# A change to a kernel

A Trainium2 kernel in raw Bass. Each change is traced through the code before it is run; then its result is given, and at the end why.

## The inputs

From the reference program:

~~~python
kernel_name = 'mk_vit_tower_cls_d1_tok_img768_r4_ca2e52'
~~~

The reference program's inputs, by name, type and shape:

~~~text
x: float32 [16, 3, 128, 128]
cls_tok: float32 [1, 1, 192]
L0_tok_pl_w: float32 [192, 3, 16, 16]
L0_tok_pl_b: float32 [192]
L0_tok_pl_dw: float32 [192, 1, 3, 3]
L0_tok_pl_pw: float32 [192, 192, 1, 1]
L0_tok_pl_pwb: float32 [192]
L0_tok_pg_w1: float32 [192, 768, 1, 1]
L0_tok_pg_b1: float32 [192]
L0_tok_pg_dw: float32 [192, 1, 3, 3]
L0_tok_pg_pw: float32 [192, 192, 1, 1]
L0_tok_pg_pwb: float32 [192]
L0_tok_pg_w2: float32 [192, 192, 1, 1]
L0_tok_pg_b2: float32 [192]
L0_tok_alpha: float32 [1, 192, 1, 1]
L0_tok_f1_dw: float32 [192, 1, 3, 3]
L0_tok_f1_pw: float32 [192, 192, 1, 1]
L0_tok_f1_pwb: float32 [192]
L0_tok_f2_dw: float32 [192, 1, 3, 3]
L0_tok_f2_pw: float32 [192, 192, 1, 1]
L0_tok_f2_pwb: float32 [192]
L0_tok_f3_dw: float32 [192, 1, 3, 3]
L0_tok_f3_pw: float32 [192, 192, 1, 1]
L0_tok_f3_pwb: float32 [192]
L0_tok_ln_g: float32 [192]
L0_tok_ln_b: float32 [192]
L0_tok_cls: float32 [1, 1, 192]
L0_attn_gamma: float32 [192]
L0_attn_beta: float32 [192]
L0_attn_w_qkv: float32 [2304, 192]
L0_attn_w_out: float32 [192, 768]
L0_attn_b_out: float32 [192]
L0_attn_sparsity: float32 []
L0_ffn_router_w: float32 [8, 192]
L0_ffn_Wg: float32 [8, 768, 192]
L0_ffn_Wu: float32 [8, 768, 192]
L0_ffn_Wd: float32 [8, 192, 768]
~~~

## The kernel

This version passes the check below. Parts that the changes do not touch are left out, as marked.

~~~python
from contextlib import ExitStack
import concourse.bass as bass
from concourse import mybir
F32 = mybir.dt.float32
F32R = mybir.dt.float32r
BF16 = mybir.dt.bfloat16
I32 = mybir.dt.int32
U32 = mybir.dt.uint32
ALU = mybir.AluOpType
ACT = mybir.ActivationFunctionType
AX = mybir.AxisListType
B, C, IMG, PATCH = 16, 3, 128, 16
G = IMG // PATCH
S = G * G
D = 192
HD = D // 2
NP_ = B * S
NT = NP_ + 2 * B
BH = B // 2
HALF = NP_ // 2
KC = C * PATCH * PATCH // 128
HEADS, DH = 12, 64
INNER = HEADS * DH
KEYS = S + 2
TT = 9
E, HID = 8, 4 * D
HC = HID // 128
EPS = 1e-5
PASSES = 5
ROWS = [128] * 8 + [NT - NP_]
ACT_TILES = (7, 5)
EARLY = 6
DVE_ROWS = 6
FREE0, FREE1 = 16512, 229344
PL_B, PL_PWB, PG_B1, PG_PWB, PG_B2, ALPHA, F1_PWB, F2_PWB = range(8)
# ... lines 36 to 47 stand in the diff
            for k in shape[1:]:
                n *= k
            n *= 2 if dt == BF16 else 4
            at = (plan[zone] + 31) // 32 * 32
            plan[zone] = at + n
            assert plan[zone] <= FREE1, (name, plan[zone])
            return nc.alloc_sbuf_tensor_at(name, list(shape), dt, offset=at)
        def sem(name):
            return ctx.enter_context(nc.semaphore(name))
        def due(v):
            return not (isinstance(v, int) and v <= 0)
        plan["kept"] = FREE0
        ident = place("kept", "ident", [128, 128], F32)
        ones = place("kept", "ones", [128, 128], F32)
# ... lines 62 to 74 left out
        wsum = place("kept", "wsum", [128, 2, 96], F32)
        wabs = place("kept", "wabs", [128, 2], F32)
        wscale = place("kept", "wscale", [128, 8], F32)
        qrank = place("kept", "qrank", [128, 7], F32)
        thr = place("kept", "thr", [128, TT], I32)
# ... lines 80 to 96 left out
        top8 = place("kept", "top8", [128, TT, 8], F32)
        idx8 = place("kept", "idx8", [128, TT, 8], U32)
        idxf = place("kept", "idxf", [128, TT, 2], F32)
# ... lines 100 to 106 stand in the diff
        patch = place("tok", "patch", [128, KC, NP_], F32)
        plw_sb = place("tok", "plw_sb", [128, KC, D], F32)
        wf_sb = place("tok", "wf_sb", [128, KC, D], F32)
        w1_sb = place("tok", "w1_sb", [128, 2, C * D], F32)
        haar_sb = place("tok", "haar_sb", [128, 2, 256], F32)
        padA = place("tok", "padA", [HD, 2, 2, G + 2, G + 2, BH], F32)
        padB = place("tok", "padB", [HD, 2, 2, G + 2, G + 2, BH], F32)
        dwA = place("tok", "dwA", [HD, 2, NP_], F32)
        dwB = place("tok", "dwB", [HD, 2, NP_], F32)
        loc = place("tok", "loc", [HD, 2, NP_], F32)
        g2 = place("tok", "g2", [HD, 2, NP_], F32)
# ... lines 118 to 141 stand in the diff
        OH = place("out", "OH", [128, HC, NT], F32R)
        OL = place("out", "OL", [128, HC, NT], F32R)
        assert plan["out"] <= plan["att"] - TT * INNER * 4
        O_AT = plan["att"] - TT * INNER * 4
        plan["moe"] = W0
# ... lines 147 to 166 left out
        PS = ctx.enter_context(nc.psum_tensor("PS", [128, 8, 512], F32))
        l_fold, l_plw, l_vecs, l_dws, l_pws = (sem(n) for n in ("l_fold", "l_plw", "l_vecs", "l_dws", "l_pws"))
        l_patch = [[sem(f"l_patch{h}{k}") for k in range(KC // 2)] for h in range(2)]
        l_wqkv, l_wout, l_ident, l_rows, l_cls, l_small = (
            sem(n) for n in ("l_wqkv", "l_wout", "l_ident", "l_rows", "l_cls", "l_small"))
        l_o = [sem(f"l_o{t}") for t in range(TT)]
        l_exp = sem("l_exp")
        pads_zero, h8_zero = sem("pads_zero"), sem("h8_zero")
        fold_done, fold_copied = sem("fold_done"), sem("fold_copied")
        tanh_done, gate_done = sem("tanh_done"), sem("gate_done")
        job_done, job_copied = sem("job_done"), sem("job_copied")
        tap_done, product_done, sum_done, mix_done = (sem(n) for n in ("tap_done", "product_done", "sum_done", "mix_done"))
        wsum_ready, wmean_ready, wmean_read = sem("wsum_ready"), sem("wmean_ready"), sem("wmean_read")
        dve_done = sem("dve_done")
        var_ready, std_ready = sem("var_ready"), sem("std_ready")
        abs_in, abs_done = sem("abs_in"), sem("abs_done")
        asum_set, far_ready, far_summed, below_done = (sem(n) for n in ("asum_set", "far_ready", "far_summed", "below_done"))
        lev_ready, signs_done = [sem("lev_ready0"), sem("lev_ready1")], [sem("signs_done0"), sem("signs_done1")]
# ... lines 185 to 195 stand in the diff
        x6_ready, xfT_done, xfh_done, xfl_done = (sem(n) for n in ("x6_ready", "xfT_done", "xfh_done", "xfl_done"))
        logits_done, diff_ready, exp2_done = sem("logits_done"), sem("diff_ready"), sem("exp2_done")
        router_split, lgT_done, lgT_copied, logits_read = (
            sem(n) for n in ("router_split", "lgT_done", "lgT_copied", "logits_read"))
        half_added = sem("half_added")
        w_hi, w_lo = sem("w_hi"), sem("w_lo")
        gu_done, silu_done, hp_done, hh_done, hl_done = (
            sem(n) for n in ("gu_done", "silu_done", "hp_done", "hh_done", "hl_done"))
        down_done, down_added = sem("down_done"), sem("down_added")
        stored = sem("stored")
        block = ctx.enter_context(nc.Block())
        JOBS = [("loc", 0), ("loc", 1), ("g", 0), (PW_PL, 0), ("g", 1), (PW_PG, 0), (PW_G2, 0), (PW_PL, 1), (PW_PG, 1),
# ... lines 208 to 227 left out
        def slot(h):
            return h % 2 * (HEADS // 2) + h // 2
        def patch_rows(b):
# ... lines 231 to 236 stand in the diff
        @block.sync
        def _(sp):
            sp.dma_start(haar_sb[:], haar).then_inc(l_fold, 16)
            sp.dma_start(w1_sb[:], w1t).then_inc(l_fold, 16)
            sp.dma_start(plw_sb[:], plw).then_inc(l_plw, 16)
            for h in range(2):
                for k in range(0, KC, 2):
                    c = slice(h * HALF, (h + 1) * HALF)
                    sp.dma_start(patch[:, k:k + 2, c], patches[:, k:k + 2, c]).then_inc(l_patch[h][k // 2], 16)
            def store_o(b, r):
                sp.wait_ge(o_ready, b + 1)
# ... lines 248 to 257 stand in the diff
                    sp.dma_start(O[0:ROWS[t], t, :], o_scr[t * 128:t * 128 + ROWS[t], :]).then_inc(l_o[t], 16)
            def load_expert(e):
                if due(3 * e):
                    sp.wait_ge(w_lo, 3 * e)
                sp.dma_start(raw_a[:], wgu_d[bass.ts(e, 1), 0:128, :].rearrange("e p n -> (e p) n")).then_inc(l_exp, 16)
                for half in range(2):
                    sp.dma_start(raw_b[64 * half:64 * half + 64, :],
                                 wgu_d[bass.ts(e, 1), 128:D, :].rearrange("e p n -> (e p) n")).then_inc(l_exp, 16)
                sp.dma_start(raw_d[:], wd_d[bass.ts(e, 1)].rearrange("e p c n -> (e p) c n")).then_inc(l_exp, 16)
# ... lines 267 to 278 left out
        def _(pool):
# ... lines 280 to 287 left out
            for half in range(2):
                pool.dma_start(router[64 * half:64 * half + 64, 1, :], router_d[128:D, :]).then_inc(l_small, 16)
# ... lines 290 to 292 left out
            for n in range(10):
                for tap in range(1, 9):
                    pool.wait_ge(product_done, 18 * n + 2 * tap + 2)
                    if due(8 * n + tap - 1):
                        pool.wait_ge(sum_done, 8 * n + tap - 1)
# ... lines 298 to 318 stand in the diff
                    if due(TT * (e - 1)):
                        pool.wait_ge(down_done, TT * (e - 1))
                pool.tensor_tensor(Wl[r][:], raw_a[:], Wh[r].bitcast(F32)[:], ALU.subtract).then_inc(w_lo, 1)
                pool.wait_ge(w_lo, 3 * e + 1)
                pool.tensor_tensor(Wm[r][64:128, :], raw_b[64:128, :], Wm[r].bitcast(F32)[64:128, :],
                                   ALU.subtract).then_inc(w_lo, 1)
                pool.wait_ge(w_lo, 3 * e + 2)
                pool.tensor_tensor(Dhl[r][:, :, D:2 * D], raw_d[:], Dhl[r].bitcast(F32)[:, :, 0:D], ALU.subtract).then_inc(w_lo, 1)
            rests(0, 0)
            rests(1, 1)
            with pool.Fori(1, E // 2) as j:
                rests(2 * j, 0)
                rests(2 * j + 1, 1)
        @block.scalar
# ... lines 333 to 339 stand in the diff
            act.activation(gate[:, 0, :], vecs[:, ALPHA, :], ACT.Tanh).then_inc(tanh_done, 1)
            act.wait_ge(fold_done, 1)
            for pc in range(2):
                act.activation(wf_sb[:, pc:pc + 3:2, :],
                               PS[:, 4 + 2 * pc, 0:2 * D].rearrange("p (c d) -> p c d", c=2), ACT.Copy).then_inc(fold_copied, 1)
                act.activation(wf_sb[:, 4 + pc, :], PS[:, 5 + 2 * pc, 0:D], ACT.Copy).then_inc(fold_copied, 1)
            act.wait_ge(pads_zero, 2)
            def copy_job(j):
                kind, h = JOBS[j]
# ... lines 349 to 351 left out
                for m in range(2):
                    ps = PS[0:HD, 2 * (j % 4) + m, :]
# ... lines 354 to 372 left out
            def products_of(n, first=0, last=9):
# ... lines 374 to 379 left out
                for tap in range(first, last):
                    if n and tap:
                        act.wait_ge(sum_done, 8 * (n - 1) + tap)
                    for m in range(2):
                        dst, src, w = tap_args(n, tap, m, DVE_ROWS, G)
                        if tap:
                            dst = products[:, tap - 1, m, :].rearrange("p (y n) -> p y n", y=G - DVE_ROWS)
# ... lines 387 to 396 left out
            def sqrt(n):
                if due(n):
                    act.wait_ge(var_ready, n)
                act.activation(rstd[:, 1, :], rstd[:, 0, :], ACT.Sqrt).then_inc(std_ready, 1)
            for n in range(3):
                sqrt(n + 1)
# ... lines 403 to 409 stand in the diff
                    act.wait_ge(lev_ready[which], p + 1)
                    for t in range(ACT_TILES[which], TT):
                        i = p * (TT - ACT_TILES[which]) + t - ACT_TILES[which]
                        if i >= 2:
                            act.wait_ge(signs_done[which], i - 1)
                        act.activation(act_junk[0:ROWS[t], i % 2, 0:n], mag[0:ROWS[t], t, :], ACT.Sign,
                                       bias=lev[0:ROWS[t], t:t + 1], scale=-1.0,
                                       accum_out=signs[0:ROWS[t], t:t + 1]).then_inc(signs_done[which], 1)
            sign_counts(0, AB, D)
            for n in range(6):
# ... lines 420 to 453 stand in the diff
                    act.wait_ge(l_o[t], 16)
                    act.activation(OA[0:ROWS[t], t, :], O[0:ROWS[t], t, :], ACT.Abs,
                                   accum_out=asum[0:ROWS[t], t:t + 1]).then_inc(abs_done, 1)
# ... lines 457 to 468 stand in the diff
                    if due(TT * (e - 1)):
                        act.wait_ge(down_done, TT * (e - 1))
                act.activation(Wh[r][:], raw_a[:], ACT.Copy).then_inc(w_hi, 1)
                act.activation(Wm[r][:], raw_b[:], ACT.Copy).then_inc(w_hi, 1)
                act.activation(Dhl[r][:, :, 0:D], raw_d[:], ACT.Copy).then_inc(w_hi, 1)
# ... lines 474 to 526 left out
        def _(pe):
            pe.wait_ge(l_fold, 32)
            for pc in range(2):
                for bank, c0, n in ((4 + 2 * pc, 0, 2 * D), (5 + 2 * pc, 2 * D, D)):
                    for k in range(2):
                        mm = pe.matmul(PS[:, bank, 0:n], haar_sb[:, k, 128 * pc:128 * pc + 128],
# ... lines 533 to 535 left out
            for j, (kind, h) in enumerate(JOBS):
# ... lines 537 to 552 left out
                if kind == PW_F3:
                    src = dw_out[DW_F3]
                    for i in range(4):
                        t = 4 * h + i
                        for k in range(2):
                            mm = pe.matmul(PS[:, b0 + i // 2, (i % 2) * D:(i % 2) * D + D],
                                           src[:, k, t * 128:t * 128 + 128], pws[:, PW_F3, k, :],
                                           start=(k == 0), stop=(k == 1))
                elif kind in ("loc", "g"):
                    w = plw_sb if kind == "loc" else wf_sb
                    for k in range(KC):
                        if kind == "loc" and k % 2 == 0:
                            pe.wait_ge(l_patch[h][k // 2], 16)
                        for m in range(2):
                            mm = pe.matmul(PS[0:HD, b0 + m, :], w[:, k, m * HD:m * HD + HD], patch[:, k, c],
                                           start=(k == 0), stop=(k == KC - 1))
                else:
                    src = g2 if kind == PW_G2 else dw_out[pw_of[kind]]
                    for m in range(2):
                        for k in range(2):
                            mm = pe.matmul(PS[0:HD, b0 + m, :], pws[:, kind, k, m * HD:m * HD + HD], src[:, k, c],
                                           start=(k == 0), stop=(k == 1))
                mm.then_inc(job_done, 1)
# ... lines 576 to 582 stand in the diff
                pe.matmul(PS[:, 0, 0:1], ones[:], far[:], start=True, stop=True).then_inc(far_summed, 1)
            sum_far(0)
            pe.wait_ge(l_ident, 16)
# ... lines 586 to 627 stand in the diff
                    pe.wait_ge(pT_copied, b)
                for h in range(HEADS):
                    tr = pe.transpose(PS[0:KEYS, 4 + h // 6, (h % 6) * KEYS:(h % 6 + 1) * KEYS], p_sb[r][:, h, :],
                                      ident[0:KEYS, 0:KEYS])
# ... lines 632 to 661 stand in the diff
                pe.wait_ge(masked2, t + 1)
                if due(t - 2):
                    pe.wait_ge(ol_done, t - 2)
                for c in range(HC):
                    tr = pe.transpose(PS[:, 2 * (t % 3) + c // 3, (c % 3) * 128:(c % 3) * 128 + ROWS[t]],
                                      O[0:ROWS[t], t, 128 * c:128 * c + 128], ident[0:ROWS[t], 0:ROWS[t]])
                tr.then_inc(oT_done, 1)
            def project(t):
# ... lines 670 to 673 left out
                for c in range(HC):
                    for x in (OH, OL):
                        mm = pe.matmul(PS[0:ROWS[t], 6 + t % 2, 0:D], x[:, c, t * 128:t * 128 + ROWS[t]], Tout[:, c, :],
# ... lines 677 to 686 left out
            for t in range(TT):
                if due(t - 3):
                    pe.wait_ge(xfl_done, t - 3)
                for c in range(2):
                    tr = pe.transpose(PS[:, t % 4, 128 * c:128 * c + ROWS[t]], X6[0:ROWS[t], t, 128 * c:128 * c + 128],
# ... lines 692 to 696 left out
            for n in range(3):
                cs = slice(352 * n, 352 * n + 352)
                ps = PS[0:E, 5 + n, 0:352]
# ... lines 700 to 704 left out
            def turn_logits():
                pe.wait_ge(lgT_copied, 3)
                for t in range(TT):
                    tr = pe.transpose(PS[0:ROWS[t], 6, E * t:E * t + E], lgT[:, t * 128:t * 128 + ROWS[t]], ident[0:E, 0:E])
                tr.then_inc(logits_done, 1)
            def gate_up(e2, k):
                r, n = k // 3, k % 3
                cs, w = moe_columns(n), BLOCKS[n][2]
# ... lines 713 to 715 left out
                for m in range(HC):
# ... lines 717 to 722 left out
                    for side in range(2):
                        c0 = side * HID + 128 * m
                        ps = PS[:, 2 * (i % 3) + side, 0:w]
# ... lines 726 to 729 left out
                        mm = pe.matmul(ps, Wm[r][0:64, c0:c0 + 128], XFl[0:64, 1, cs], start=False, stop=True)
                    mm.then_inc(gu_done, 1)
            def down(e2, k):
# ... lines 733 to 738 left out
                for i in range(3):
# ... lines 740 to 744 left out
                    cs = slice(128 * i, 128 * i + ROWS[t])
                    ps = PS[0:ROWS[t], 6 + d % 2, 0:2 * D]
                    for m in range(HC):
                        both = (ps, hH[k % 2][:, m, cs], Dhl[r][:, m, :])
                        rest = (ps[:, 0:D], hL[k % 2][:, m, cs], Dhl[r][:, m, 0:D])
                        for n_, mm_ in enumerate((both, rest) if m < HC - 1 else (rest, both)):
                            mm = pe.matmul(*mm_, start=(m == 0 and n_ == 0), stop=(m == HC - 1 and n_ == 1))
# ... lines 752 to 764 left out
        def _(dve):
            count = [0]
            def link(*steps):
                for ins in steps:
                    count[0] += 1
                    ins.then_inc(dve_done, 1)
                dve.wait_ge(dve_done, count[0])
# ... lines 772 to 781 stand in the diff
            dve.tensor_reduce(wabs[:, 1:2], wsum[:, 1, 0:24], AX.X, ALU.add).then_inc(wsum_ready, 1)
            dve.wait_ge(tanh_done, 1)
            dve.tensor_scalar(gate[:, 1, :], gate[:, 0, :], 1.0, 0.5, ALU.add, ALU.mult).then_inc(gate_done, 1)
            dve.wait_ge(gate_done, 1)
            dve.tensor_scalar(gate[:, 2, :], gate[:, 1, :], -1.0, 1.0, ALU.mult, ALU.add).then_inc(gate_done, 1)
            dve.tensor_tensor(gate[:, 3, :], gate[:, 1, :], vecs[:, PG_B2, :], ALU.mult).then_inc(gate_done, 1)
            dve.wait_ge(wmean_ready, 1)
            dve.tensor_scalar(wscale[:, 0:1], PS[:, 7, 0:1], 1.0 / (3 * INNER * D), None, ALU.mult).then_inc(wmean_read, 1)
            dve.tensor_scalar(wscale[:, 1:2], PS[:, 7, 1:2], 1.0 / (INNER * D), None, ALU.mult).then_inc(wmean_read, 1)
            dve.wait_ge(wmean_read, 2)
            link(dve.tensor_scalar(wscale[:, 2:4], wscale[:, 0:2], 1e-8, 0.5, ALU.add, ALU.mult))
            link(dve.scalar_tensor_tensor(wscale[:, 4:5], wscale[:, 0:1], wscale[:, 0:1], wscale[:, 0:1],
                                          ALU.mult, ALU.bypass))
            link(dve.tensor_scalar(wscale[:, 4:5], wscale[:, 4:5], float(DH) ** -0.5, None, ALU.mult))
# ... lines 796 to 803 stand in the diff
            link(dve.scalar_tensor_tensor(Tout[:].rearrange("p c n -> p (c n)"), flat, wscale[:, 3:4],
                                          neg1[:, 0:HC * D], ALU.is_gt, ALU.subtract))
            dve.wait_ge(l_dws, 16)
            def depthwise(n):
                for tap in range(9):
                    for m in range(2):
                        if due(18 * n + 2 * tap + m - 1):
                            dve.wait_ge(tap_done, 18 * n + 2 * tap + m - 1)
                        dst, src, w = tap_args(n, tap, m, 0, DVE_ROWS)
                        if tap == 0:
                            dve.tensor_scalar(dst, src, w, None, ALU.mult).then_inc(tap_done, 1)
# ... lines 815 to 831 left out
            def row(n, k):
                return rows[:, n, :].unsqueeze(1).to_broadcast([128, k, D])
# ... lines 834 to 863 left out
            norm(H, H, 8)
            link(dve.tensor_tensor(H[:, 0:8, :], H[:, 0:8, :], row(LN_G, 8), ALU.mult))
            link(dve.tensor_tensor(H[:, 0:8, :], H[:, 0:8, :], row(LN_B, 8), ALU.add))
# ... lines 867 to 874 stand in the diff
            dve.tensor_tensor(router_l[:], router[:, 0, :], router_h.bitcast(F32)[:, 0, :], ALU.subtract).then_inc(router_split, 1)
            dve.tensor_tensor(router_h[64:128, 1, :], router[64:128, 1, :], router_h.bitcast(F32)[64:128, 1, :],
                              ALU.subtract).then_inc(router_split, 1)
            for k, n in ((1, D), (2, INNER)):
# ... lines 879 to 905 left out
            def select(which, mag, n, k, start, slope):
# ... lines 907 to 958 left out
                link(dve.tensor_reduce(thr.bitcast(F32)[:], pick[:], AX.X, ALU.min))
                dve.wait_ge(far_summed, which + 1)
                link(dve.tensor_copy(far_i[0:1, :], PS[0:1, 0, 0:1]))
                left = dve.value_load(far_i[0:1, 0:1], min_val=0, max_val=NT)
                with dve.If(left > 0):
# ... lines 964 to 997 stand in the diff
                if due(b):
                    dve.wait_ge(exp_done, b)
                dve.tensor_tensor(s_sb[:].rearrange("p (k h) n -> p k h n", k=2), sc,
                                  m.unsqueeze(3).to_broadcast([KEYS, 2, 6, KEYS]), ALU.subtract).then_inc(shifted, 1)
            def normalize(b, r):
                dve.wait_ge(pv_done, b + 1)
                pv = PS[0:KEYS, 6:8, 0:6 * (DH + 1)].rearrange("p k (h d) -> p k h d", h=6)
                rc = mx[:, 1, :].rearrange("p (k h) -> p k h", k=2)
                dve.reciprocal(rc.unsqueeze(3), pv[:, :, :, DH:DH + 1]).then_inc(recip_done, 1)
                dve.wait_ge(recip_done, b + 1)
                if not (isinstance(b, int) and b < 2):
                    if due(16 * b - 16 * r):
                        dve.wait_ge(o_stored[r], 16 * b - 16 * r)
                dve.tensor_tensor(o_b[r][:].rearrange("p (k h) d -> p k h d", k=2), pv[:, :, :, 0:DH],
# ... lines 1012 to 1030 stand in the diff
            select(1, OA, INNER, 2, 1.74, 0.489)
            for t in range(TT):
                p = ROWS[t]
                dve.scalar_tensor_tensor(O[0:p, t, :], OA[0:p, t, :], thr.bitcast(F32)[0:p, t:t + 1], O[0:p, t, :],
                                         ALU.is_ge, ALU.mult).then_inc(masked2, 1)
            def rest_o(t):
                dve.wait_ge(oh_done, t + 1)
                cs = slice(t * 128, t * 128 + ROWS[t])
# ... lines 1039 to 1055 left out
            for t in range(TT):
                dve.wait_ge(xfh_done, t + 1)
                cs = slice(t * 128, t * 128 + ROWS[t])
# ... lines 1059 to 1137 left out
def kernel(**inputs):
# ... lines 1139 to 1142 left out
    tok = {k[7:]: v for k, v in a.items() if k.startswith("L0_tok_")}
# ... lines 1144 to 1151 left out
    arrays = {
# ... lines 1153 to 1156 left out
        "haar": c(haar_matrix(np).astype(np.float32).reshape(2, 128, 256).transpose(1, 0, 2)),
        "ident": np.eye(128, dtype=np.float32),
        "vecs": c(vecs.reshape(8, 2, HD).transpose(2, 0, 1)),
        "dws": c(dws.reshape(2, HD, 5, 9).transpose(1, 0, 2, 3)),
# ... lines 1161 to 1167 stand in the diff
        "wgu": c(wgu),
        "wd": c(a["L0_ffn_Wd"].transpose(0, 2, 1).reshape(E, HC, 128, D).transpose(0, 2, 1, 3)),
    }
# ... lines 1171 to 1176 left out
~~~

## The check

Each version is built for the chip and then run in the instruction-level simulator with its race detector on. The run must end, and the outputs must be finite and agree with the reference within bounds. A version can fail by a data race, a semaphore race, a deadlock, NaN or inf, wrong values, a read of memory that it has not written, or a refusal by the build. The simulator fills memory that was never written with NaN and refuses most reads of bytes that still belong to an earlier tile. The race detector takes semaphore waits and drains, with what follows from them, as order. Queue order serves between TensorE's matmuls and transposes, except in the row-tile case below; on another engine it does not order a compute instruction's write after an earlier compute instruction's read, whatever the distance. It also counts as data races, when nothing orders them, two engines on one PSUM bank and 32-partition quadrant, reads included; two matmuls from different row tiles of one tiling mode into one bank and quadrant; and two Pool instructions in which different Q7 cores both read or both write the same 16 partitions, the cores being counted from each operand's start partition. A wait on an engine's compute instruction covers its earlier compute instructions. Most reads of SBUF or PSUM bytes last written under another tensor's name are refused, padding included.

## Change 1, to the kernel above

~~~diff
--- before.py
+++ after.py
@@ -36,12 +36,15 @@
 F3_PWB, LN_G, LN_B, GAMMA, BETA, B_OUT, CLS0, CLS1 = range(8)
 DW_PL, DW_PG, DW_F1, DW_F2, DW_F3 = range(5)
 PW_PL, PW_PG, PW_G2, PW_F1, PW_F2, PW_F3 = range(6)
+V_TILES = [0, 1, 2, 3, 8, 4, 5, 6, 7]
+V_FIRST = 5
 BLOCKS = [(0, 3, 384), (3, 3, 384), (6, 3, NT - 768)]
 def build_tower(nc, patches, plw, w1t, haar, ident_d, vecs_d, dws_d, pws_d, rows_d, sparsity, wqkv_d, wout_d,
                 router_d, iota_d, wgu_d, wd_d, out):
     ctx = ExitStack()
     with ctx:
         o_scr = nc.dram_tensor("o_scratch", (NT, INNER), F32, kind="Internal").ap()
+        v_scr = nc.dram_tensor("v_scratch", (NT, HEADS * (DH + 1)), F32, kind="Internal").ap()
         plan = {}
         def place(zone, name, shape, dt):
             n = 1
@@ -100,7 +103,7 @@
         topw = place("kept", "topw", [128, 4, TT], F32)
         wsel = place("kept", "wsel", [128, 2, TT, E], F32)
         wE = place("kept", "wE", [128, TT, E], F32)
-        Tqkv = place("kept", "Tqkv", [HD, 2, 3 * INNER], F32R)
+        Tqkv = place("kept", "Tqkv", [128, 2, 3 * INNER], F32R)
         Tout = place("kept", "Tout", [128, HC, D], F32R)
         W0 = plan["kept"]
         plan["tok"] = W0
@@ -118,24 +121,24 @@
         t1 = place("tok", "t1", [HD, 2, NP_], F32)
         pws = place("tok", "pws", [HD, 6, 2, D], F32)
         products = place("tok", "products", [HD, 8, 2, (G - DVE_ROWS) * G * BH], F32)
-        wq_raw = place("tok", "wq_raw", [HD, 2, 3 * INNER], F32)
+        wq_raw = place("tok", "wq_raw", [128, 2, 3 * INNER], F32)
         wo_raw = place("tok", "wo_raw", [128, HC, D], F32)
         neg1 = place("tok", "neg1", [128, 3 * INNER], F32)
         plan["att"] = W0
-        Z = place("att", "Z", [128, TT, D], F32)
+        Z = place("att", "Z", [128, TT, 256], F32)
         AB = place("att", "AB", [128, TT, D], F32)
-        XH = place("att", "XH", [HD, 2, NT], F32R)
-        XL = place("att", "XL", [HD, 2, NT], F32R)
+        XH = place("att", "XH", [128, 2, NT], F32R)
+        XL = place("att", "XL", [128, NT], F32R)
         QKT = place("att", "QKT", [128, 12, NT], F32)
         qk_b = [place("att", f"qk_b{r}", [128, 12, KEYS], F32) for r in range(2)]
-        xh_b = [place("att", f"xh_b{r}", [HD, 2, KEYS], F32R) for r in range(2)]
-        xl_b = [place("att", f"xl_b{r}", [HD, 2, KEYS], F32R) for r in range(2)]
         v_b = [place("att", f"v_b{r}", [KEYS, HEADS, DH + 1], F32) for r in range(2)]
         s_sb = place("att", "s_sb", [KEYS, HEADS, KEYS], F32)
         p_sb = [place("att", f"p_sb{r}", [KEYS, HEADS, KEYS], F32) for r in range(2)]
-        pT_sb = place("att", "pT_sb", [KEYS, HEADS, KEYS], F32)
+        pT_sb = [place("att", f"pT_sb{r}", [KEYS, HEADS, KEYS], F32) for r in range(2)]
         o_b = [place("att", f"o_b{r}", [KEYS, HEADS, DH], F32) for r in range(2)]
         mx = place("att", "mx", [KEYS, 2, HEADS], F32)
+        plan["values"] = plan["att"]
+        vt = place("values", "vt", [128, TT, HEADS, DH + 1], F32)
         O = place("att", "O", [128, TT, INNER], F32)
         plan["out"] = W0
         OA = place("out", "OA", [128, TT, INNER], F32)
@@ -185,11 +188,14 @@
         count_done = [[sem(f"count_done{w}{p}") for p in range(PASSES)] for w in range(2)]
         bit_step = [sem("bit_step0"), sem("bit_step1")]
         masked1, xT_done, xh_done, xl_done = (sem(n) for n in ("masked1", "xT_done", "xh_done", "xl_done"))
-        qk_done, qk_copied_a, qk_copied_d = sem("qk_done"), sem("qk_copied_a"), sem("qk_copied_d")
-        qkb_ready, xb_ready = sem("qkb_ready"), sem("xb_ready")
-        scores_done, v_done, pT_done, pv_done = (sem(n) for n in ("scores_done", "v_done", "pT_done", "pv_done"))
+        ones_set = sem("ones_set")
+        qkv_done, qkv_copied_a, qkv_copied_d = sem("qkv_done"), sem("qkv_copied_a"), sem("qkv_copied_d")
+        v_stored = [sem("v_stored0"), sem("v_stored1")]
+        qkb_ready = sem("qkb_ready")
+        v_loaded = [sem("v_loaded0"), sem("v_loaded1")]
+        scores_done, pT_done, pv_done = (sem(n) for n in ("scores_done", "pT_done", "pv_done"))
         max_done, shifted, exp_done = sem("max_done"), sem("shifted"), sem("exp_done")
-        pT_copied, v_copied, recip_done, o_ready = (sem(n) for n in ("pT_copied", "v_copied", "recip_done", "o_ready"))
+        pT_copied, recip_done, o_ready = (sem(n) for n in ("pT_copied", "recip_done", "o_ready"))
         o_stored = [sem("o_stored0"), sem("o_stored1")]
         masked2, oT_done, oh_done, ol_done = (sem(n) for n in ("masked2", "oT_done", "oh_done", "ol_done"))
         proj_done, proj_added = sem("proj_done"), sem("proj_added")
@@ -231,6 +237,8 @@
             return bass.DynSlice(b + (b // BH) * (HALF - BH), S, step=BH)
         def batch_cols(t, b):
             return t[:, :, patch_rows(b)], t[:, :, NP_:NT].rearrange("p c (k b) -> p c k b", k=2)[:, :, :, bass.ts(b, 1)]
+        def qkv_bank(i):
+            return (6 + i) % 8
         def moe_columns(n):
             t0, nt, w = BLOCKS[n]
             return slice(t0 * 128, t0 * 128 + w)
@@ -248,10 +256,29 @@
                 sp.dma_start(o_scr[patch_rows(b), :], o_b[r][0:S].rearrange("p h d -> p (h d)")).then_inc(o_stored[r], 16)
                 sp.dma_start(o_scr[NP_:NT, :].rearrange("(k b) n -> k b n", k=2)[:, bass.ts(b, 1), :],
                              o_b[r][S:KEYS].rearrange("p h d -> p (h d)").unsqueeze(1)).then_inc(o_stored[r], 16)
+            def load_v(b, r):
+                if due(b - 1):
+                    sp.wait_ge(pv_done, b - 1)
+                sp.dma_start(v_b[r][0:S].rearrange("p h d -> p (h d)"), v_scr[patch_rows(b), :]).then_inc(v_loaded[r], 16)
+                sp.dma_start(v_b[r][S:KEYS].rearrange("p h d -> p (h d)").unsqueeze(1),
+                             v_scr[NP_:NT, :].rearrange("(k b) n -> k b n", k=2)[:, bass.ts(b, 1), :]).then_inc(v_loaded[r], 16)
+            for i, t in enumerate(V_TILES):
+                sp.wait_ge(qkv_copied_a, i + 1)
+                sp.wait_ge(qkv_copied_d, i + 1)
+                sp.dma_start(v_scr[t * 128:t * 128 + ROWS[t], :], vt[0:ROWS[t], t].rearrange("p h d -> p (h d)"))\
+                  .then_inc(v_stored[i // V_FIRST], 16)
+            sp.wait_ge(v_stored[0], 16 * V_FIRST)
+            load_v(0, 0)
+            load_v(1, 1)
+            sp.wait_ge(v_stored[1], 16 * (TT - V_FIRST))
             for half in range(2):
-                with sp.Fori(half * (BH // 2), (half + 1) * (BH // 2)) as j:
-                    store_o(2 * j, 0)
-                    store_o(2 * j + 1, 1)
+                with sp.Fori(half * (BH // 2), (half + 1) * (BH // 2) - half) as j:
+                    for r in range(2):
+                        store_o(2 * j + r, r)
+                        load_v(2 * j + 2 + r, r)
+                if half:
+                    store_o(B - 2, 0)
+                    store_o(B - 1, 1)
                 sp.wait_ge(o_stored[0], 16 * BH * (half + 1))
                 sp.wait_ge(o_stored[1], 16 * BH * (half + 1))
                 for t in range(4 * half, 4 * half + 4 + half):
@@ -298,21 +325,6 @@
                     f, h = DWS[n]
                     dst = dw_out[f][:, :, h * HALF + DVE_ROWS * G * BH:(h + 1) * HALF]
                     pool.tensor_tensor(dst, dst, products[:, tap - 1], ALU.add).then_inc(sum_done, 1)
-            def x_copies(b, r):
-                if due(b - 1):
-                    pool.wait_ge(v_done, b - 1)
-                for src, dst in ((XH, xh_b[r]), (XL, xl_b[r])):
-                    a, c = batch_cols(src.bitcast(F32), b)
-                    pool.tensor_copy(dst[:, :, 0:S], a)
-                    last = pool.tensor_copy(dst[:, :, S:KEYS].unsqueeze(3), c)
-                last.then_inc(xb_ready, 1)
-            pool.wait_ge(xh_done, 6)
-            pool.wait_ge(xl_done, 6)
-            x_copies(0, 0)
-            x_copies(1, 1)
-            with pool.Fori(1, B // 2) as j:
-                x_copies(2 * j, 0)
-                x_copies(2 * j + 1, 1)
             def rests(e, r):
                 pool.wait_ge(w_hi, 3 * (e + 1))
                 if not (isinstance(e, int) and e < 2):
@@ -333,7 +345,9 @@
         def _(act):
             act.dma_start(vecs[:], vecs_d).then_inc(l_vecs, 16)
             act.dma_start(dws[:], dws_d).then_inc(l_dws, 16)
-            act.dma_start(wq_raw[:], wqkv_d).then_inc(l_wqkv, 16)
+            act.dma_start(wq_raw[:, 0, :], wqkv_d[0:128, :]).then_inc(l_wqkv, 16)
+            for half in range(2):
+                act.dma_start(wq_raw[64 * half:64 * half + 64, 1, :], wqkv_d[128:D, :]).then_inc(l_wqkv, 16)
             act.dma_start(wo_raw[:], wout_d).then_inc(l_wout, 16)
             act.dma_start(pws[:], pws_d).then_inc(l_pws, 16)
             act.wait_ge(l_vecs, 16)
@@ -403,7 +417,7 @@
             act.wait_ge(abs_in, 1)
             act.wait_ge(asum_set, 1)
             for t in range(TT):
-                act.activation(AB[0:ROWS[t], t, :], Z[0:ROWS[t], t, :], ACT.Abs,
+                act.activation(AB[0:ROWS[t], t, :], Z[0:ROWS[t], t, 0:D], ACT.Abs,
                                accum_out=asum[0:ROWS[t], t:t + 1]).then_inc(abs_done, 1)
             def sign_counts(which, mag, n):
                 for p in range(PASSES - 1):
@@ -420,34 +434,31 @@
                 g, c = n // 2, n % 2
                 w = 512 if g < 2 else 32
                 act.wait_ge(xT_done, n + 1)
-                act.activation(XH[:, c, 512 * g:512 * g + w], PS[0:HD, 3 * c + g, 0:w], ACT.Copy).then_inc(xh_done, 1)
+                act.activation(XH[:, c, 512 * g:512 * g + w], PS[:, 3 * c + g, 0:w], ACT.Copy).then_inc(xh_done, 1)
+            act.wait_ge(ones_set, 1)
+            for i, t in enumerate(V_TILES):
+                act.wait_ge(qkv_done, 2 * i + 1)
+                act.activation(vt[0:ROWS[t], t, 0:6, 0:DH],
+                               PS[0:ROWS[t], qkv_bank(2 * i), 0:6 * DH].rearrange("p (h d) -> p h d", h=6),
+                               ACT.Copy).then_inc(qkv_copied_a, 1)
             for q in range(0, 36, 2):
-                act.wait_ge(qk_done, q + 1)
-                act.activation(QKT[:, q // 3, 352 * (q % 3):352 * (q % 3) + 352], PS[:, (6 + q) % 8, 0:352],
-                               ACT.Copy).then_inc(qk_copied_a, 1)
-            def copy_pT(b):
+                act.wait_ge(qkv_done, 2 * TT + q + 1)
+                act.activation(QKT[:, q // 3, 352 * (q % 3):352 * (q % 3) + 352], PS[:, qkv_bank(2 * TT + q), 0:352],
+                               ACT.Copy).then_inc(qkv_copied_a, 1)
+            def copy_pT(b, r):
                 act.wait_ge(pT_done, b + 1)
-                if due(b):
-                    act.wait_ge(pv_done, b)
-                act.activation(pT_sb[:].rearrange("p (k h) n -> p k h n", k=2),
+                if due(b - 1):
+                    act.wait_ge(pv_done, b - 1)
+                act.activation(pT_sb[r][:].rearrange("p (k h) n -> p k h n", k=2),
                                PS[0:KEYS, 4:6, 0:6 * KEYS].rearrange("p k (h n) -> p k h n", h=6),
                                ACT.Copy).then_inc(pT_copied, 1)
-            def copy_v(b, r):
-                act.wait_ge(v_done, b + 1)
-                if due(b - 1):
-                    act.wait_ge(pv_done, b - 1)
-                act.activation(v_b[r][:, :, 0:DH].rearrange("p (k h) d -> p k h d", k=2),
-                               PS[0:KEYS, 2:4, 0:384].rearrange("p k (h d) -> p k h d", h=6),
-                               ACT.Copy).then_inc(v_copied, 1)
             def exp(b, r):
                 act.wait_ge(shifted, b + 1)
                 if due(b - 1):
                     act.wait_ge(pT_done, b - 1)
                 act.activation(p_sb[r][:], s_sb[:], ACT.Exp, scale=wscale[0:KEYS, 4:5]).then_inc(exp_done, 1)
-            copy_v(0, 0)
-            copy_v(1, 1)
             exp(0, 0)
-            copy_pT(0)
+            copy_pT(0, 0)
             exp(1, 1)
             def magnitudes(tiles):
                 for t in tiles:
@@ -457,12 +468,11 @@
             for first, end in ((1, EARLY), (EARLY, B // 2)):
                 with act.Fori(first, end) as j:
                     for k in range(2):
-                        copy_pT(2 * j + (k - 1))
-                        copy_v(2 * j + k, k)
+                        copy_pT(2 * j + (k - 1), 1 - k)
                         exp(2 * j + k, k)
                 if end == EARLY:
                     magnitudes(range(4))
-            copy_pT(B - 1)
+            copy_pT(B - 1, 1)
             def highs(e, r):
                 act.wait_ge(l_exp, 64 * (e + 1))
                 if not (isinstance(e, int) and e < 2):
@@ -576,7 +586,7 @@
                 if j == 0:
                     pe.wait_ge(wsum_ready, 2)
                     pe.wait_ge(fold_copied, 4)
-                    pe.matmul(PS[:, 7, 0:1], ones[0:HD, :], wabs[0:HD, 0:1], start=True, stop=True)
+                    pe.matmul(PS[:, 7, 0:1], ones[:, :], wabs[:, 0:1], start=True, stop=True)
                     pe.matmul(PS[:, 7, 1:2], ones[:, :], wabs[:, 1:2], start=True, stop=True).then_inc(wmean_ready, 1)
             def sum_far(which):
                 pe.wait_ge(far_ready, which + 1)
@@ -586,42 +596,42 @@
             for g in range(3):
                 for c in range(2):
                     for t in range(4 * g, min(4 * g + 4, TT)):
-                        pe.wait_ge(masked1, t + 1)
-                        tr = pe.transpose(PS[0:HD, 3 * c + g, (t % 4) * 128:(t % 4) * 128 + ROWS[t]],
-                                          Z[0:ROWS[t], t, c * HD:c * HD + HD], ident[0:ROWS[t], 0:ROWS[t]])
+                        pe.wait_ge(masked1, TT + t + 1)
+                        tr = pe.transpose(PS[:, 3 * c + g, (t % 4) * 128:(t % 4) * 128 + ROWS[t]],
+                                          Z[0:ROWS[t], t, c * 128:c * 128 + 128], ident[0:ROWS[t], 0:ROWS[t]])
                     tr.then_inc(xT_done, 1)
             pe.wait_ge(xh_done, 6)
             pe.wait_ge(xl_done, 6)
-            for q in range(36):
-                m, n = q // 3, q % 3
-                if due((q - 8) // 2 + 1):
-                    pe.wait_ge(qk_copied_a if q % 2 == 0 else qk_copied_d, (q - 8) // 2 + 1)
-                for c in range(2):
-                    for x in (XH, XL):
-                        mm = pe.matmul(PS[:, (6 + q) % 8, 0:352], Tqkv[:, c, 128 * m:128 * m + 128],
-                                       x[:, c, 352 * n:352 * n + 352], start=(c == 0 and x is XH), stop=(c == 1 and x is XL))
-                mm.then_inc(qk_done, 1)
+            for i in range(2 * TT + 36):
+                if due((i - 8) // 2 + 1):
+                    pe.wait_ge(qkv_copied_a if i % 2 == 0 else qkv_copied_d, (i - 8) // 2 + 1)
+                if i < 2 * TT:
+                    t, k = V_TILES[i // 2], i % 2
+                    ts = slice(t * 128, t * 128 + ROWS[t])
+                    ps = PS[0:ROWS[t], qkv_bank(i), 0:6 * DH]
+                    cs = slice(2 * INNER + 384 * k, 2 * INNER + 384 * k + 384)
+                    pe.matmul(ps, XH[:, 0, ts], Tqkv[:, 0, cs], start=True, stop=False)
+                    pe.matmul(ps, XL[:, ts], Tqkv[:, 0, cs], start=False, stop=False)
+                    mm = pe.matmul(ps, XH[:, 1, ts], Tqkv[:, 1, cs], start=False, stop=True)
+                else:
+                    m, n = (i - 2 * TT) // 3, (i - 2 * TT) % 3
+                    ts = slice(352 * n, 352 * n + 352)
+                    ps = PS[:, qkv_bank(i), 0:352]
+                    cs = slice(128 * m, 128 * m + 128)
+                    pe.matmul(ps, Tqkv[:, 0, cs], XH[:, 0, ts], start=True, stop=False)
+                    pe.matmul(ps, Tqkv[:, 0, cs], XL[:, ts], start=False, stop=False)
+                    mm = pe.matmul(ps, Tqkv[:, 1, cs], XH[:, 1, ts], start=False, stop=True)
+                mm.then_inc(qkv_done, 1)
             def scores(b, r):
                 pe.wait_ge(qkb_ready, b + 1)
-                if due(b):
-                    pe.wait_ge(shifted, b)
+                if due(b - 1):
+                    pe.wait_ge(shifted, b - 1)
                 for h in range(HEADS):
                     p = 64 * (h % 2)
-                    mm = pe.matmul(PS[0:KEYS, h % 2, (h // 2) * KEYS:(h // 2 + 1) * KEYS],
+                    mm = pe.matmul(PS[0:KEYS, 2 * r + h % 2, (h // 2) * KEYS:(h // 2 + 1) * KEYS],
                                    qk_b[r][p:p + 64, h // 2, :], qk_b[r][p:p + 64, 6 + h // 2, :],
                                    start=True, stop=True)
                 mm.then_inc(scores_done, 1)
-            def values(b, r):
-                pe.wait_ge(xb_ready, b + 1)
-                if due(b):
-                    pe.wait_ge(v_copied, b)
-                for k in range(2):
-                    for c in range(2):
-                        for x in (xh_b, xl_b):
-                            mm = pe.matmul(PS[0:KEYS, 2 + k, 0:384], x[r][:, c, :],
-                                           Tqkv[:, c, 2 * INNER + 384 * k:2 * INNER + 384 * k + 384],
-                                           start=(c == 0 and x is xh_b), stop=(c == 1 and x is xl_b))
-                mm.then_inc(v_done, 1)
             def transposed(b, r):
                 pe.wait_ge(exp_done, b + 1)
                 if due(b):
@@ -632,30 +642,25 @@
                 tr.then_inc(pT_done, 1)
             def weighted(b, r):
                 pe.wait_ge(pT_copied, b + 1)
-                pe.wait_ge(v_copied, b + 1)
+                pe.wait_ge(v_loaded[r], 16 * (b - r) + 32)
                 if due(b):
                     pe.wait_ge(o_ready, b)
                 for h in range(HEADS):
-                    mm = pe.matmul(PS[0:KEYS, 6 + h // 6, (h % 6) * (DH + 1):(h % 6 + 1) * (DH + 1)], pT_sb[:, slot(h), :],
+                    mm = pe.matmul(PS[0:KEYS, 6 + h // 6, (h % 6) * (DH + 1):(h % 6 + 1) * (DH + 1)], pT_sb[r][:, slot(h), :],
                                    v_b[r][:, h, :], start=True, stop=True)
                 mm.then_inc(pv_done, 1)
-            pe.wait_ge(qk_copied_a, 17)
-            pe.wait_ge(qk_copied_d, 17)
-            values(0, 0)
-            pe.wait_ge(qk_copied_a, 18)
-            pe.wait_ge(qk_copied_d, 18)
+            pe.wait_ge(qkv_copied_a, TT + 18)
+            pe.wait_ge(qkv_copied_d, TT + 18)
             scores(0, 0)
-            values(1, 1)
             scores(1, 1)
             transposed(0, 0)
-            weighted(0, 0)
             with pe.Fori(1, B // 2) as j:
                 for k in range(2):
                     scores(2 * j + k, k)
                     transposed(2 * j + (k - 1), 1 - k)
-                    values(2 * j + k, k)
-                    weighted(2 * j + (k - 1), 1 - k)
+                    weighted(2 * j + (k - 2), k)
             transposed(B - 1, 1)
+            weighted(B - 2, 0)
             weighted(B - 1, 1)
             pe.wait_ge(o_ready, B)
             def turn_o(t):
@@ -772,10 +777,13 @@
             link(dve.memset(ones[:], 1.0))
             dve.memset(asum[:], 1.0).then_inc(asum_set, 1)
             link(dve.memset(wabs[:], 0.0))
-            dve.wait_ge(l_wqkv, 16)
-            link(dve.tensor_reduce(wsum[0:HD, 0, :], wq_raw[:].rearrange("p c (a n) -> p (c a) n", n=48), AX.X, ALU.add,
-                                   apply_absolute_value=True))
-            dve.tensor_reduce(wabs[0:HD, 0:1], wsum[0:HD, 0, :], AX.X, ALU.add).then_inc(wsum_ready, 1)
+            dve.wait_ge(l_wqkv, 48)
+            link(dve.memset(wsum[64:128, 0, 48:96], 0.0),
+                 dve.tensor_reduce(wsum[:, 0, 0:48], wq_raw[:, 0, :].rearrange("p (a n) -> p a n", n=48), AX.X, ALU.add,
+                                   apply_absolute_value=True),
+                 dve.tensor_reduce(wsum[0:64, 0, 48:96], wq_raw[0:64, 1, :].rearrange("p (a n) -> p a n", n=48), AX.X,
+                                   ALU.add, apply_absolute_value=True))
+            dve.tensor_reduce(wabs[:, 0:1], wsum[:, 0, :], AX.X, ALU.add).then_inc(wsum_ready, 1)
             dve.wait_ge(l_wout, 16)
             link(dve.tensor_reduce(wsum[:, 1, 0:24], wo_raw[:].rearrange("p c (a n) -> p (c a) n", n=48), AX.X, ALU.add,
                                    apply_absolute_value=True))
@@ -796,8 +804,8 @@
             link(dve.tensor_tensor(wscale[:, 5:6], wscale[:, 0:1], wscale[:, 1:2], ALU.mult))
             link(dve.tensor_scalar(wscale[:, 6:8], wscale[:, 2:4], -1.0, None, ALU.mult))
             for c in range(2):
-                link(dve.tensor_scalar(neg1[0:HD, :], wq_raw[:, c, :], wscale[0:HD, 6:7], None, ALU.is_lt))
-                link(dve.scalar_tensor_tensor(Tqkv[:, c, :], wq_raw[:, c, :], wscale[0:HD, 2:3], neg1[0:HD, :],
+                link(dve.tensor_scalar(neg1[:], wq_raw[:, c, :], wscale[:, 6:7], None, ALU.is_lt))
+                link(dve.scalar_tensor_tensor(Tqkv[:, c, :], wq_raw[:, c, :], wscale[:, 2:3], neg1[:],
                                               ALU.is_gt, ALU.subtract))
             flat = wo_raw[:].rearrange("p c n -> p (c n)")
             link(dve.tensor_scalar(neg1[:, 0:HC * D], flat, wscale[:, 7:8], None, ALU.is_lt))
@@ -867,8 +875,8 @@
             dve.wait_ge(l_cls, 32)
             norm(H, Z, TT)
             norm(Z, Z, TT)
-            link(dve.tensor_tensor(Z[:], Z[:], row(GAMMA, TT), ALU.mult))
-            dve.tensor_tensor(Z[:], Z[:], row(BETA, TT), ALU.add).then_inc(abs_in, 1)
+            link(dve.tensor_tensor(Z[:, :, 0:D], Z[:, :, 0:D], row(GAMMA, TT), ALU.mult))
+            dve.tensor_tensor(Z[:, :, 0:D], Z[:, :, 0:D], row(BETA, TT), ALU.add).then_inc(abs_in, 1)
             dve.wait_ge(l_small, 80)
             dve.tensor_copy(router_h[:], router[:]).then_inc(router_split, 1)
             dve.wait_ge(router_split, 1)
@@ -964,34 +972,46 @@
                     select_by_bits(bit_step[which], mag, n, k)
             dve.wait_ge(abs_done, TT)
             select(0, AB, D, 1, 1.43, 0.566)
-            for t in range(TT):
-                p = ROWS[t]
-                dve.scalar_tensor_tensor(Z[0:p, t, :], AB[0:p, t, :], thr.bitcast(F32)[0:p, t:t + 1], Z[0:p, t, :],
-                                         ALU.is_ge, ALU.mult).then_inc(masked1, 1)
+            for dst, src in ((slice(D, 256), slice(128, D)), (slice(0, D), slice(0, D))):
+                if dst.start == 0:
+                    dve.wait_ge(masked1, TT)
+                for t in range(TT):
+                    p = ROWS[t]
+                    dve.scalar_tensor_tensor(Z[0:p, t, dst], AB[0:p, t, src], thr.bitcast(F32)[0:p, t:t + 1],
+                                             Z[0:p, t, src], ALU.is_ge, ALU.mult).then_inc(masked1, 1)
             for n in range(6):
                 g, c = n // 2, n % 2
                 w = 512 if g < 2 else 32
+                cs = slice(512 * g, 512 * g + w)
                 dve.wait_ge(xh_done, n + 1)
-                dve.tensor_tensor(XL[:, c, 512 * g:512 * g + w], PS[0:HD, 3 * c + g, 0:w],
-                                  XH.bitcast(F32)[:, c, 512 * g:512 * g + w], ALU.subtract).then_inc(xl_done, 1)
+                if c == 0:
+                    dve.tensor_tensor(XL[:, cs], PS[:, g, 0:w], XH.bitcast(F32)[:, 0, cs], ALU.subtract).then_inc(xl_done, 1)
+                else:
+                    dve.tensor_tensor(XH[64:128, 1, cs], PS[64:128, 3 + g, 0:w], XH.bitcast(F32)[64:128, 1, cs],
+                                      ALU.subtract).then_inc(xl_done, 1)
+            dve.memset(vt[:, :, :, DH:DH + 1], 1.0).then_inc(ones_set, 1)
+            dve.wait_ge(ones_set, 1)
+            for i, t in enumerate(V_TILES):
+                dve.wait_ge(qkv_done, 2 * i + 2)
+                dve.tensor_copy(vt[0:ROWS[t], t, 6:12, 0:DH],
+                                PS[0:ROWS[t], qkv_bank(2 * i + 1), 0:6 * DH].rearrange("p (h d) -> p h d", h=6))\
+                   .then_inc(qkv_copied_d, 1)
+            for q in range(1, 36, 2):
+                dve.wait_ge(qkv_done, 2 * TT + q + 1)
+                dve.tensor_copy(QKT[:, q // 3, 352 * (q % 3):352 * (q % 3) + 352], PS[:, qkv_bank(2 * TT + q), 0:352])\
+                   .then_inc(qkv_copied_d, 1)
             link(dve.tensor_tensor(H[:], H[:], row(B_OUT, TT), ALU.add))
-            for r in range(2):
-                link(dve.memset(v_b[r][:, :, DH:DH + 1], 1.0))
-            for q in range(1, 36, 2):
-                dve.wait_ge(qk_done, q + 1)
-                dve.tensor_copy(QKT[:, q // 3, 352 * (q % 3):352 * (q % 3) + 352], PS[:, (6 + q) % 8, 0:352])\
-                   .then_inc(qk_copied_d, 1)
-            dve.wait_ge(qk_copied_a, 18)
-            dve.wait_ge(qk_copied_d, 18)
+            dve.wait_ge(qkv_copied_a, TT + 18)
+            dve.wait_ge(qkv_copied_d, TT + 18)
             def qk_copies(b, r):
                 if due(b - 1):
                     dve.wait_ge(scores_done, b - 1)
                 a, c = batch_cols(QKT, b)
                 dve.tensor_copy(qk_b[r][:, :, 0:S], a)
                 dve.tensor_copy(qk_b[r][:, :, S:KEYS].unsqueeze(3), c).then_inc(qkb_ready, 1)
-            def shift(b):
+            def shift(b, r):
                 dve.wait_ge(scores_done, b + 1)
-                sc = PS[0:KEYS, 0:2, 0:6 * KEYS].rearrange("p k (h n) -> p k h n", h=6)
+                sc = PS[0:KEYS, 2 * r:2 * r + 2, 0:6 * KEYS].rearrange("p k (h n) -> p k h n", h=6)
                 m = mx[:, 0, :].rearrange("p (k h) -> p k h", k=2)
                 dve.tensor_reduce(m, sc, AX.X, ALU.max).then_inc(max_done, 1)
                 dve.wait_ge(max_done, b + 1)
@@ -1012,19 +1032,22 @@
                                   rc.unsqueeze(3).to_broadcast([KEYS, 2, 6, DH]), ALU.mult).then_inc(o_ready, 1)
             qk_copies(0, 0)
             qk_copies(1, 1)
-            shift(0)
+            shift(0, 0)
             qk_copies(2, 0)
-            shift(1)
-            normalize(0, 0)
+            shift(1, 1)
             with dve.Fori(1, B // 2 - 1) as j:
                 for k in range(2):
-                    qk_copies(2 * j + k + 1, 1 - k)
-                    shift(2 * j + k)
-                    normalize(2 * j + (k - 1), 1 - k)
+                    if k:
+                        qk_copies(2 * j + 2, 0)
+                    else:
+                        qk_copies(2 * j + 1, 1)
+                    shift(2 * j + k, k)
+                    normalize(2 * j + (k - 2), k)
             qk_copies(B - 1, 1)
-            shift(B - 2)
+            shift(B - 2, 0)
+            normalize(B - 4, 0)
+            shift(B - 1, 1)
             normalize(B - 3, 1)
-            shift(B - 1)
             normalize(B - 2, 0)
             normalize(B - 1, 1)
             dve.wait_ge(abs_done, 2 * TT)
@@ -1161,7 +1184,7 @@
         "pws": c(pws.reshape(6, 2, HD, D).transpose(2, 0, 1, 3)),
         "rows": c(rows),
         "sparsity": c(a["L0_attn_sparsity"].reshape(1)),
-        "wqkv": c(a["L0_attn_w_qkv"].T.reshape(2, HD, 3 * INNER).transpose(1, 0, 2)),
+        "wqkv": c(a["L0_attn_w_qkv"].T),
         "wout": c(a["L0_attn_w_out"].T.reshape(HC, 128, D).transpose(1, 0, 2)),
         "router": c(a["L0_ffn_router_w"].T),
         "iota": c(np.tile(np.arange(E, dtype=np.float32), (128, 1))),
~~~

### Trace

1. The hunks in order.
- Names: `V_TILES`, `V_FIRST`, and DRAM `v_scr`.
- `Tqkv`, `wq_raw` and `XH` go to 128 partitions, `Z` to 256 columns, `XL` to one chunk. The `xh_b`/`xl_b` tiles go, `pT_sb` is doubled, and `vt` overlays `O`.
- Semaphores: `qk_*`, `xb_ready`, `v_done`, `v_copied` go; `qkv_*`, `ones_set`, `v_stored`, `v_loaded` come. `qkv_bank(i)` is (6+i)%8.
- SP stores `vt` tiles and loads `v_b`. The Pool copies are deleted.
- ACT: three weight DMAs, `XH` copies, `vt` and `QKT` copies, `copy_pT(b, r)`.
- PE: wider sum, transposes, 54 QKV groups, scores in banks 2r and 2r+1, `weighted` one batch later.
- DVE: weight sums, thresholds, masking in two passes, low parts, `vt` copies, a new `shift`/`normalize` order.
- Host: `wqkv` is the plain transpose.

2. Weights. `wq_raw[:, 0, :]` holds rows 0..127; both halves of chunk 1 hold rows 128..191. The three DMAs give 48, which is awaited. The mean takes 48 groups over 128 partitions plus 48 over 64, with a memset zero at `wsum[64:128, 0, 48:96]`: each weight counts once. The `link` waits before the second reduce.

3. Masking. The first pass copies columns 128..191, masked, to 192..255. The second writes 0..191 in place, and `dve.wait_ge(masked1, TT)` stands before it, so its write follows the first pass's read. PE waits on `TT + t + 1`, which covers both passes for tile t. `norm`'s body is left out, so its handling of the 256-wide `Z` is not visible.

4. Split. `XH[64:128, 1]` becomes the remainder of the same 64 features whose high parts stay at 0..63. With duplicated weights, three matmuls give hi·T0 + lo·T0 + (hi+lo)·T1. The DVE in-place subtract has one PSUM and one SBUF operand, both at partition 64. All banks 0..5 are read before PE passes `xh_done` 6 and `xl_done` 6.

5. QKV ring. i=8 reuses bank 6 and waits `qkv_copied_a` ≥ 1, the copy of i=0. i=9 waits `qkv_copied_d` ≥ 1. i=53 waits 23, the copy of i=45. The totals are 9 + 18 = 27 per side, matching `TT + 18`.

6. Space. Does `OA` now run into `QKT`? Z 9216 + AB 6912 + XH 8448 + XL 4224 = 28800 bytes, and `OA` needs 27648: no overlap. `vt` (28080 bytes) starts where `O` does, and nothing is placed beyond it in that zone. SP writes `O` only after both `v_stored` waits, so the readers of `vt` are finished.

7. V through DRAM. The first five tiles (0..3, 8) give 80, enough for batches 0..7. The rest are awaited before batch 8's load. `load_v(b)` waits `pv_done` ≥ b-1, which is `weighted(b-2)`, the last reader of that buffer. `weighted` waits 16(b-r)+32: 32 for b=0 and 1, 64 for b=2, 256 for b=14. The Trainium skill's DMA page warns against two transfers sharing a semaphore where partial counts could mislead; here each wait is for the full count of all issued loads. SP's loops store 0..7 and load 2..9, then store 8..13 and load 10..15, then store 14 and 15.

8. Deadlock? PE: scores(2), transposed(1), weighted(0), scores(3), transposed(2), weighted(1). DVE: shift(2) then normalize(0), which needs weighted(0), which needs copy_pT(0). In the tail, normalize(12), shift(15), normalize(13) meet scores(15) and weighted(13) in step. ACT's magnitudes after copy_pT(10) wait on store 7, which needs weighted(7), already able to run. No cycle appears.

9. `pT_sb[r]`: copy_pT(b) waits `pv_done` ≥ b-1, so weighted(b-2) has finished. Score banks: scores(b) waits `shifted` ≥ b-1, so shift(b-2) has read banks 2r and 2r+1. Both hold.

10. What else did the old wait `shifted` ≥ b protect? `mx` has a single max row: `m = mx[:, 0, :]`, not split by r. shift(b) first issues `dve.tensor_reduce(m, sc, AX.X, ALU.max)`, writing it, and last issues the subtract, reading it. The reduce of shift(b) must therefore follow the subtract of shift(b-1). Formerly scores(b) waited for `shifted` ≥ b, so `scores_done` ≥ b+1 carried that order.

11. First trip now. shift(0): reduce, wait `max_done` 1, subtract reading `m`. qk_copies(2): wait `scores_done` ≥ 1, two copies. shift(1): wait `scores_done` ≥ 2, then the reduce writes `m`. scores(1) waits `qkb_ready` ≥ 2, which was raised by qk_copies(1), before shift(0); its `due(b - 1)` is due(0), false. So no wait covers shift(0)'s subtract, and `exp_done` is awaited only after the reduce.

12. Second trip: shift(2) waits `scores_done` ≥ 3. scores(2) waits `qkb_ready` 3 (qk_copies(2), which covers shift(0) only) and `shifted` ≥ 1. shift(1)'s subtract is uncovered, since normalize(0) comes after shift(2). From shift(3) on, `dve.wait_ge(recip_done, b + 1)` inside the preceding normalize waits on a later DVE instruction and so covers the previous subtract. The tail has normalize(12) between shift(14) and shift(15).

13. Could DVE queue order close steps 11 and 12? The check says that on an engine other than TensorE queue order does not order a write after an earlier read, whatever the distance. The two copies between therefore do not help.

14. The reciprocal row `mx[:, 1]` is safe: weighted(b) waits `o_ready` ≥ b, and normalize(b) waits `pv_done` ≥ b+1.

15. Weighing: values, counts and space hold on the printed lines. The unordered overwrite of `mx[:, 0]` by shift(1) against shift(0)'s read, repeated by shift(2) against shift(1), exists on every schedule. The forecast is that the race detector will report a data race on `mx` at the start of attention.

Verdict before the run: it fails with a data race (chance of passing: 8 in 100).

### Result

The version failed with a data race.

~~~text
RaceCondition: Single-core race (core 0)
WRITE(mx_127) without proper synchronization with prior op READ(mx_127) which is DVE instruction #507, but this WRITE is only synchronized with DVE instructions through #506.
Prior Instruction I-5368 : DVE TensorTensor wait:S[max_done]>=1 out=[dt.float32@s_sb_120_set:[[792, 66], [1, 792]]] in=[dt.float32@PS_set:[[4096, 66], [512, 2], [1, 396]], dt.float32@mx_127_set:[[24, 66], [1, 12], [0, 66]]] op=AluOpType.subtract  update:S[shifted]++1
Current Instruction I-5373 : DVE TensorReduce wait:S[scores_done]>=2 out=[dt.float32@mx_127_set:[[24, 66], [1, 12]]] in=[dt.float32@PS_set+1024:[[4096, 66], [512, 2], [66, 6], [1, 66]]] op=AluOpType.max axis=AxisListType.X  update:S[max_done]++1
~~~

## Trying a fix

Steps 10 and 11 found this fault. `mx_127` is the max row: I-5368 is shift(0)'s subtract, waiting `max_done` >= 1; I-5373 is shift(1)'s reduce, waiting only `scores_done` >= 2. The reduce needs `shifted` >= b, which also cures step 12's repeat.

~~~diff
--- before.py
+++ after.py
@@ -1012,4 +1012,6 @@
             def shift(b, r):
                 dve.wait_ge(scores_done, b + 1)
+                if due(b):
+                    dve.wait_ge(shifted, b)
                 sc = PS[0:KEYS, 2 * r:2 * r + 2, 0:6 * KEYS].rearrange("p k (h n) -> p k h n", h=6)
                 m = mx[:, 0, :].rearrange("p (k h) -> p k h", k=2)
~~~

The b-th increment of `shifted` comes from shift(b-1)'s subtract, so every later reduce is ordered after that read of `mx[:, 0, :]`. The subtract is already ahead in the DVE queue, so no cycle is added, and PE keeps `shifted` >= b-1 with its two score bank pairs. No space or increment count moves. The remaining risk is a fault later in attention, or in the expert stage, that the first one hid; the printed waits there look complete. Chance of passing: 84 in 100.

The patched version passed the check.

The pass confirms that the `shifted` wait orders the row's reuse, and the check reports no deadlock and no further fault; the patched version was not run on a chip. The patch cures the fault for the check. It adds order only for the reduces of shift(1) and shift(2); from shift(3) on, the `recip_done` wait already gave that order. A max row per parity in `mx` is another place to mend, unproven here.

## Why change 1 failed

The deciding rule is the check's: on DVE, queue order does not order a write after an earlier read. Before the change, `pe.wait_ge(shifted, b)` in `scores` put the subtract ahead of the next reduce by way of `scores_done`.

The Trainium skill's TensorE page gives VectorE a strict FIFO queue, and here qk_copies(2) puts two copies between the two instructions.

On a chip. Only the checker objects to this; by the code and the pages no harm to the result on a chip follows (not run).

The trace in hindsight. Steps 10 and 11 decided it: they name the single max row, the lost wait and the exact pair. Step 13 rightly refuses queue order and the two copies as a cover. The result settles that the first trip is met first; step 12's second pair, shift(2) against shift(1), was not reached in the failing run, and the patched version's wait covers it too. Step 14's order for the reciprocal row holds on the printed lines, and the patched version passed with that row left as it was. Step 3 left `norm` open because its body is not printed.

To carry over. When a producer's wait is relaxed from the previous batch to the one before it because its buffer was doubled, list every other buffer that wait also protected: here a scratch row, neither doubled nor given its own wait, lost its write-after-read order on the same engine.
